# A change to a kernel

A Trainium2 kernel in raw Bass. Each change is traced through the code before it is run; then its result is given, and at the end why.

## The inputs

From the reference program:

~~~python
kernel_name = 'mk_cond_seq_d1_seqx_r2_45b632'
~~~

The reference program's inputs, by name, type and shape:

~~~text
x: float32 [2, 2048, 512]
cond_1024: float32 [2, 512]
L0_cond_Wqkv: float32 [512, 1536]
L0_cond_Wproj: float32 [512, 512]
L0_cond_bproj: float32 [512]
L0_cond_W1: float32 [512, 2048]
L0_cond_b1: float32 [2048]
L0_cond_W2: float32 [2048, 512]
L0_cond_b2: float32 [512]
L0_cond_g1: float32 [512]
L0_cond_be1: float32 [512]
L0_cond_g2: float32 [512]
L0_cond_be2: float32 [512]
L0_cond_Wada: float32 [512, 3072]
L0_cond_bada: float32 [3072]
~~~

## The kernel

This version passes the check below. Parts that the changes do not touch are left out, as marked.

~~~python
from contextlib import ExitStack
import concourse.bass as bass
from concourse import mybir
F32 = mybir.dt.float32
F32R = mybir.dt.float32r
BF16 = mybir.dt.bfloat16
ACT = mybir.ActivationFunctionType
ALU = mybir.AluOpType
AX = mybir.AxisListType
P = 128
BATCH, SEQ, D = 2, 2048, 512
HEADS, HD = 16, 32
HID = 4 * D
TOK = BATCH * SEQ
KT = D // P
HT = HID // P
CH = 512
NCH = TOK // CH
TT = CH // P
# ... lines 20 to 22 left out
QC = SEQ // CH
SCALE = float(HD) ** -0.5
EPS = 1e-5
# ... lines 26 to 28 left out
V_ROWS = 56
M_SHA, M_SCA, M_GTA, M_SHM, M_SCM, M_GTM = 0, 4, 8, 12, 16, 20
def raw(ap):
    return ap.bitcast(F32)
def terms(a_hi, a_lo, b_hi, b_lo):
    return ((a_hi, b_hi), (a_lo, b_hi), (a_hi, b_lo))
def await_count(eng, carrier, sem, value):
    eng.wait_ge(sem, value)
    eng.sem_inc(carrier, 1)
class Common:
    def __init__(self, nc, ctx):
        def sb(name, shape, dt=F32):
            return ctx.enter_context(nc.sbuf_tensor(name, shape, dt))
        def dram(name, shape):
            return nc.dram_tensor(name, shape, F32, kind="Internal").ap()
        self.ident = sb("ident", [P, P])
        self.mask_row = sb("mask_row", [P, CH], BF16)
        self.ones = sb("ones", [P, P])
        self.vcol = sb("vcol", [P, V_ROWS])
        self.cond_t = sb("cond_t", [P, KT, BATCH])
# ... lines 49 to 51 left out
        self.qk = dram("qk_scratch", (2, 2, D, TOK))
        self.v = dram("v_scratch", (TOK, D))
        self.m = dram("m_scratch", (QC, 2, GH * CH))
        self.o = dram("o_scratch", (NG, P, SEQ))
        self.x2 = dram("x2_scratch", (TOK, D))
        self.xm2 = dram("xm2_scratch", (D, TOK))
        self.gates = dram("gate_scratch", (2 * BATCH * KT, P))
        self.o_stored = [ctx.enter_context(nc.semaphore(f"b_o_stored{u}")) for u in range(2)]
        with ExitStack() as staged:
            self.xn = staged.enter_context(nc.sbuf_tensor("xn", [P, TT, D], F32))
            self.y32 = staged.enter_context(nc.sbuf_tensor("y32", [P, 2, CH], F32))
        self.gate = sb("gate", [P, 2, BATCH, D])
        self.gbias = sb("gbias", [P, BATCH, D])
class Early:
    MROW = GH * TT
    def __init__(self, nc, ctx):
        def sb(name, shape, dt=F32):
            return ctx.enter_context(nc.sbuf_tensor(name, shape, dt))
        def over(*parts):
            with ExitStack() as staged:
                return [staged.enter_context(nc.sbuf_tensor(name, shape, dt)) for name, shape, dt in parts]
# ... lines 73 to 79 stand in the diff
        at = over(*((n, [P, KT, D], F32) for n in ("under_p_hi0", "p_full0", "under_p_hi1", "p_full1", "under_o_hi0", "o_in0")))
        self.p_full, self.o_in = at[1:4:2], at[5]
        self.k_st = sb("k_st0", [P, GH, SEQ], F32R)
        self.qx_st = sb("qx_st", [P, 2, GH, CH], F32R)
        self.v_sb = sb("v_sb0", [P, KEYT, P])
        self.q_st = sb("q_st", [P, 2, GH, CH], F32R)
        self.part = sb("part", [P, 2, self.MROW, QC])
# ... lines 87 to 90 left out
class Sums:
    def __init__(self, plan, pooled):
        self.plan, self.pooled = plan, pooled
        self.adds, self.released, done = [], [], 0
        for s, (pos, kt) in enumerate(plan.steps):
# ... lines 96 to 105 left out
    def direct(self, s):
        pos, kt = self.plan.steps[s]
        return kt not in self.pooled[self.plan.order[pos]]
    def first_direct(self, s):
        pos, _ = self.plan.steps[s]
        return self.direct(s) and not any(self.direct(r) for r in range(s) if self.plan.steps[r][0] == pos)
    def first_add(self, s):
        pos, kt = self.plan.steps[s]
# ... lines 114 to 116 left out
class Plan:
    POOLED = {3: (0, 1, 2, 4, 5, 6, 8, 9, 10, 12), 2: (0, 1, 2, 4, 5, 6, 8, 9), 1: (0, 1, 2, 4), 0: ()}
    POOLED_LAST = {3: (0, 1, 2, 4, 5, 6, 8, 9, 10, 12), 2: (0, 1, 4, 7), 1: (), 0: ()}
    def __init__(self):
        self.order = list(range(QC))[::-1]
        self.steps = [(pos, kt) for pos, c in enumerate(self.order) for kt in range((c + 1) * TT)]
# ... lines 123 to 135 left out
        self.sums = {True: Sums(self, self.POOLED), False: Sums(self, self.POOLED_LAST)}
# ... lines 137 to 142 left out
        span, total, spent, at, passed = sum(weight.values()), sum(price), 0, 0, 0
        self.items, self.items_at = [], {b: [] for b in weight}
# ... lines 145 to 160 left out
        first = [i for d, i in self.items_at[1] if not d]
# ... lines 162 to 164 left out
        at = 0
        for b in range(2, self.NB + 2):
            until = len(rest) * min(b - 1, LAST - 1) // (LAST - 1)
            found = rest[at:until]
            at = until
# ... lines 170 to 189 left out
    def norm(self, it):
        return not isinstance(it, int) and it[0] == "norm"
    def diagonal(self, s):
        pos, kt = self.steps[s]
        return kt >= self.order[pos] * TT
    def mid(self, s):
        pos, kt = self.steps[s]
# ... lines 197 to 203 left out
    def queue(self, more):
        return self.items if more else self.tail
    def own_until(self):
        return max(b for b, found in self.tail_at.items() for _, i in found if not self.norm(self.tail[i]))
    def group(self, g, it):
        return g + (1 if not isinstance(it, int) and it[0] == 0 else 0)
    def through(self, pos, more=True):
# ... lines 211 to 214 left out
def newton_rstd(nc, dve, link, ve, sd, r, t):
    link(nc.vector.reciprocal(r, sd))
    link(nc.vector.tensor_tensor(t, r, r, ALU.mult))
    link(nc.vector.tensor_tensor(t, t, ve, ALU.mult))
    link(nc.vector.tensor_scalar(t, t, -0.5, 1.5, ALU.mult, ALU.add))
    link(nc.vector.tensor_tensor(r, r, t, ALU.mult))
def phase_qkv(nc, K, E, L, x, cond, wada, bada, vecs, wqkv):
    with ExitStack() as ctx:
        def sb(name, shape, dt=F32):
            return ctx.enter_context(nc.sbuf_tensor(name, shape, dt))
        def pb(name, shape):
# ... lines 226 to 235 stand in the diff
        vrow = sb("vrow", [V_ROWS, P])
        xm_hi = sb("xm_hi", [P, 2, KT, CH], F32R)
# ... lines 238 to 246 stand in the diff
        ve = sb("ve", [P, TT])
        sd = sb("sd", [P, TT])
        rstd = sb("rstd", [P, TT])
        tmp = sb("tmp", [P, TT])
        one_sc = sb("one_sc", [P, BATCH, KT])
        tp = [pb(f"tp{i}", [P, CH]) for i in range(2)]
        acc = [pb(f"acc{i}", [P, CH]) for i in range(4)]
        misc = pb("misc", [P, CH])
# ... lines 255 to 266 stand in the diff
        x_free = sem("a_x_free")
        var_ready = sem("a_var_ready")
        sd_ready = sem("a_sd_ready")
        xn_ready = sem("a_xn_ready")
        tp_ready = sem("a_tp_ready")
        tp_free = sem("a_tp_free")
        xm_ready = sem("a_xm_ready")
        acc_ready = sem("a_acc_ready")
        acc_free = sem("a_acc_free")
# ... lines 276 to 280 left out
        chain = sem("a_dve_chain")
        k_loaded = [sem(f"a_k_loaded{kc}") for kc in range(QC)]
        qx_loaded = [sem(f"a_qx_loaded{u}") for u in range(2)]
        q_loaded = sem("a_q_loaded")
        mod_loaded = sem("a_mod_loaded")
        mod_summed = sem("a_mod_summed")
# ... lines 287 to 293 left out
        held = sem("a_wait_carrier")
        held_dve = sem("a_dve_wait_carrier")
        block = ctx.enter_context(nc.Block())
        def part(w):
            return slice(w * D, (w + 1) * D)
        count = {}
        for n in (4, 5, 6):
# ... lines 301 to 306 stand in the diff
            return [(i // (KT * BATCH), i // BATCH % KT, i % BATCH) for i in range(4 * j, 4 * j + 4)]
        def opened(n, j):
            start = sum(c for at, c in count.items() if at < (n, j))
            return list(range(start, min(start + count[n, j], len(L.opening)) if (n, j) in count else len(L.opening) if n == NCH else start))
        def bank(i):
            return i % 2 if i < WIDE else (i - WIDE) % 4
        def values(n):
            return xs[:, 1, :, :] if n == NCH - 1 else st_v[:, :, :]
        def last_user(i):
# ... lines 316 to 334 stand in the diff
                    sp.dma_start(raw(dst[row * HD:(row + 1) * HD, pos, :, :]),
                                 K.qk[0, hl, 0:P, L.order[pos] * CH:(L.order[pos] + 1) * CH]
                                 .rearrange("(h r) n -> r h n", r=HD)).then_inc(loaded, 16)
            def load_k(kc):
                cols = slice(kc * CH, (kc + 1) * CH)
                for row, hl in enumerate((0, 1, 0)):
                    sp.dma_start(raw(E.k_st[row * HD:(row + 1) * HD, :, cols]),
                                 K.qk[1, hl, 0:P, cols].rearrange("(h r) n -> r h n", r=HD)).then_inc(k_loaded[kc], 16)
            for n in range(2, NCH):
                if n == NCH - 1:
                    sp.wait_ge(qk_stored[0], 32 * (QC + 1))
                    load_queries(0, E.qx_st, qx_loaded[0])
                sp.wait_ge(x_free, n - 1)
                load_x(n, n % 2)
# ... lines 349 to 355 stand in the diff
                if n == QC + 1:
                    sp.wait_ge(small_pe, 4)
                    sp.wait_ge(qk_stored[1], 32 * 2)
                    load_k(0)
                if n > QC:
                    sp.wait_ge(qk_stored[1], 32 * (n - QC + 2))
                    load_k(n - QC)
            load_queries(1, E.qx_st, qx_loaded[1])
            sp.wait_ge(small_dve, 4)
# ... lines 365 to 371 left out
            for hl, t in enumerate((E.m_hi, E.m_lo)):
                sp.dma_start(K.m[0, hl, :].rearrange("(r n) -> r n", n=P), raw(t[:, 0, :])).then_inc(m_stored, 16)
            sp.wait_ge(m_stored, 32)
            sp.dma_start(raw(E.q_st[3 * HD:3 * HD + 2, 0, :, :]),
# ... lines 376 to 379 left out
        def _(pool):
            nc.gpsimd.memset(K.ident[:, :], 0.0).then_inc(c_ready, 1)
            nc.gpsimd.memset(K.mask_row[:, :], 0.0).then_inc(c_ready, 1)
            nc.gpsimd.memset(K.ones[:, :], 1.0).then_inc(c_ready, 1)
            pool.wait_ge(c_ready, 3)
            nc.gpsimd.affine_select(out=K.ident[:, :], in_=K.ident[:, :], compare_op=ALU.not_equal, fill=1.0, base=0,
# ... lines 386 to 420 stand in the diff
            def body(n, u, more):
                if more:
                    std(n + 1)
                for j in range(2 * KT):
                    if j % KT == 0:
                        act.wait_ge(qk_stored[j // KT], 32 * (n + 1))
                    act.wait_ge(acc_ready, NT * n + j + 1 + 1)
                    nc.scalar.activation(st_hi[:, j // KT, j % KT, :], acc[j % 4][:, :], ACT.Copy).then_inc(hi_ready, 1)
# ... lines 429 to 434 left out
            def store_qk(n, half):
                act.wait_ge(acc_free, NT * n + KT * (half + 1) + 4)
                for part, st in enumerate((st_hi, st_lo)):
                    act.dma_start(K.qk[half, part, :, n * CH:(n + 1) * CH].rearrange("(t p) n -> p t n", p=P),
                                  raw(st[:, half, :, :])).then_inc(qk_stored[half], 16)
            for half in range(2):
                act.sem_inc(qk_stored[half], 32)
            act.sem_inc(v_stored, 16)
# ... lines 443 to 446 left out
        def _(dve):
            links = [0]
            def link(ins):
                links[0] += 1
                ins.then_inc(first_chain, 1)
                dve.wait_ge(first_chain, links[0])
# ... lines 453 to 483 stand in the diff
                                            ALU.subtract, ALU.mult).then_inc(xn_ready, 1)
                dve.wait_ge(xn_ready, TT * (n + 1))
                dve.sem_inc(x_free, 1)
            def modulate(n, u, t):
                b = n // (NCH // BATCH)
                dve.wait_ge(tp_ready, n * KT + t + 1 + 1)
                nc.vector.tensor_scalar(y32[:, t % 2, :], tp[t % 2][:, :], aff(b, 0, t), aff(b, 1, t),
                                        ALU.mult, ALU.add).then_inc(tp_free, 1)
                dve.wait_ge(tp_free, n * KT + t + 1 + 2)
                nc.vector.tensor_copy(xm_hi[:, u, t, :], y32[:, t % 2, :]).then_inc(xm_ready, 1)
                dve.wait_ge(xm_ready, 2 * (n * KT + t) + 1)
                nc.vector.tensor_tensor(xm_lo[:, u, t, :], y32[:, t % 2, :], raw(xm_hi[:, u, t, :]),
                                        ALU.subtract).then_inc(xm_ready, 1)
            def aff(b, which, t):
                return K.aff1[:, b, which, t:t + 1]
            def late_modulation():
                dve.wait_ge(small_pe, 4)
                ps = misc[:, 0:2 * (M1 - M0) * BATCH].rearrange("p (m b r) -> p b m r", b=BATCH, r=2)
                for b in range(BATCH):
                    link(nc.vector.tensor_tensor(K.mod[:, b, M0:M1], ps[:, b, :, 0], K.vcol[:, V_BADA + M0:V_BADA + M1], ALU.add))
                    link(nc.vector.tensor_scalar(one_sc[:, b, :], K.mod[:, b, M_SCM:M_SCM + KT], 1.0, None, ALU.add))
                    link(nc.vector.tensor_tensor(K.aff2[:, b, 0, :], one_sc[:, b, :], K.vcol[:, V_G2:V_G2 + KT], ALU.mult))
                    link(nc.vector.tensor_tensor(K.aff2[:, b, 1, :], one_sc[:, b, :], K.vcol[:, V_BE2:V_BE2 + KT], ALU.mult))
                    link(nc.vector.tensor_tensor(K.aff2[:, b, 1, :], K.aff2[:, b, 1, :], K.mod[:, b, M_SHM:M_SHM + KT], ALU.add))
# ... lines 508 to 529 stand in the diff
                                                raw(st_hi[:, j // KT, j % KT, :]), ALU.subtract).then_inc(acc_free, 1)
                    else:
                        dve.wait_ge(acc_ready, NT * n + j + 1 + 1)
                        if j == 2 * KT:
                            dve.wait_ge(v_stored, 16 * (n + 1))
                        ins = nc.vector.tensor_copy(values(n)[:, j - 2 * KT, :], acc[j % 4][:, :])
                        ins.then_inc(acc_free, 1)
                dve.wait_ge(acc_free, NT * (n + 1) + 4)
                dve.sem_inc(v_ready, 1)
            def item(i):
# ... lines 540 to 543 left out
                most = E.part[:, pos, h * TT + t, kc:kc + 1]
                if kc == L.order[pos]:
                    await_count(dve, held_dve, mx_ready, i + 1)
                    nc.vector.tensor_tensor_reduce(unused[:, bank(i), 0:w], src[:, 0:w], K.mask_row[:, CH - w:], 1.0, LOWEST,
                                                   ALU.add, ALU.max, most).then_inc(mx_free, 1)
# ... lines 549 to 551 left out
                if i == len(L.batch[0]) - 1:
                    dve.wait_ge(mx_free, i + 1)
                    nc.vector.tensor_reduce(E.mcol[:, 0, :], E.part[:, 0, :, :], AX.X, ALU.max).then_inc(mcol_ready, 1)
            def turned(i, m):
                dve.wait_ge(mx_ready, i + 1)
                nc.vector.tensor_scalar(E.m_hi[:, 0, :], m, -1.0, None, ALU.mult).then_inc(m_ready, 1)
                dve.wait_ge(m_ready, 1)
                nc.vector.scalar_tensor_tensor(out=E.m_lo[:, 0, :], in0=m, scalar=-1.0, in1=raw(E.m_hi[:, 0, :]),
                                               op0=ALU.mult, op1=ALU.subtract).then_inc(m_ready, 1)
                dve.wait_ge(m_ready, 2)
                dve.sem_inc(mx_free, 1)
# ... lines 563 to 605 stand in the diff
                    pe.wait_ge(xn_ready, TT * (n + 1))
# ... lines 607 to 620 stand in the diff
                            ops = terms(w_hi[:, t, cols], w_lo[:, t, cols], xm_hi[:, u, t, :], xm_lo[:, u, t, :])
                        else:
                            cols = slice((j - 2 * KT) * P, (j - 2 * KT + 1) * P)
                            ops = terms(xm_hi[:, u, t, cols], xm_lo[:, u, t, cols], w_hi[:, t, 2 * D:], w_lo[:, t, 2 * D:])
                        for k, (a, b) in enumerate(ops):
                            ins = nc.tensor.matmul(acc[j % 4][:, :], a, b, start=(t == 0 and k == 0),
                                                   stop=(t == KT - 1 and k == 2))
                        if t == KT - 1:
                            ins.then_inc(acc_ready, 1)
                        for i in opened(n, j)[t:t + 1]:
# ... lines 631 to 643 stand in the diff
                if at == 2 * ((M1 - M0) * BATCH - 1):
                    ins.then_inc(small_pe, 1)
            def item(i):
                it, out = L.opening[i], mx[bank(i)]
                if last_user(i) >= 0:
                    pe.wait_ge(mx_free, last_user(i) + 1)
                if i == 0:
                    pe.wait_ge(small_dve, 4)
                if i == WIDE:
                    pe.wait_ge(tp_free, KT * NCH + 2)
                if isinstance(it, int):
                    pe.wait_ge(mcol_ready, 1)
                    nc.tensor.transpose(out[0:E.MROW, 0:P], E.mcol[:, 0, :], K.ident[:, :]).then_inc(mx_ready, 1)
                    return
                pos, h, t, kc, w = it
                if i in (0, len(L.batch[0])):
                    pe.wait_ge(qx_loaded[pos], 48)
                if pos == 0 and h == t == 0:
# ... lines 662 to 668 stand in the diff
                item(i)
def phase_attention(nc, K, E, L, wproj, bproj):
    ROWS, MROWS = 3 * HD, 3 * HD + 2
    BUF = 5
    RING = 3
    SQ = 32
    PREPARE = L.own_until() + 1
    with ExitStack() as ctx:
        def sb(name, shape, dt=F32):
            return ctx.enter_context(nc.sbuf_tensor(name, shape, dt))
        def pb(name, shape):
            return ctx.enter_context(nc.psum_tensor(name, shape, F32))
        def sem(name):
            return ctx.enter_context(nc.semaphore(name))
# ... lines 683 to 693 left out
        part, mcol, m_hi, m_lo = E.part, E.mcol, E.m_hi, E.m_lo
# ... lines 695 to 699 left out
        k_loaded = [[sem(f"b_k_loaded{u}{kc}") for kc in range(QC)] for u in range(2)]
        v_loaded = [sem(f"b_v_loaded{u}") for u in range(2)]
# ... lines 702 to 730 left out
        held = sem("b_wait_carrier")
# ... lines 732 to 748 left out
        def ready_count(g, n, more=True):
# ... lines 750 to 759 left out
        def _(sp):
            def place(g):
                return g // (HEADS // GH), g % (HEADS // GH)
            def load_k(g, u, kc):
                b, gg = place(g)
                cols = slice(kc * CH, (kc + 1) * CH)
# ... lines 766 to 777 left out
            def load_v(g, u):
                b, gg = place(g)
                sp.dma_start(v_sb[u][:, :, :],
                             K.v[bass.ds(b * SEQ, SEQ), bass.ds(gg * P, P)].rearrange("(t p) d -> p t d", p=P)).then_inc(v_loaded[u], 16)
# ... lines 782 to 784 left out
            def store_m_load_q(g, pos):
                load_queries(g, pos, q_st, q_loaded)
                await_count(sp, held, m_ready, 2 * (QC * g + pos + 1))
                for hl, t in enumerate((m_hi, m_lo)):
                    sp.dma_start(K.m[pos, hl, :].rearrange("(r n) -> r n", n=P), raw(t[:, pos % 2, :])).then_inc(m_stored, 16)
# ... lines 790 to 863 left out
        def _(pool):
# ... lines 865 to 873 left out
            def add(g, s, more):
# ... lines 875 to 944 left out
        def _(dve):
# ... lines 946 to 965 left out
            def turn(g, ready, pos, bank):
                n = QC * g + pos
                dve.wait_ge(mx_ready, ready + 1)
                dve.wait_ge(m_stored, 32 * n + 32)
                m = bank[0:E.MROW, 0:P]
                nc.vector.tensor_scalar(m_hi[:, pos % 2, :], m, -1.0, None, ALU.mult).then_inc(m_ready, 1)
                dve.wait_ge(m_ready, 2 * n + 1)
                nc.vector.scalar_tensor_tensor(out=m_lo[:, pos % 2, :], in0=m, scalar=-1.0, in1=raw(m_hi[:, pos % 2, :]),
                                               op0=ALU.mult, op1=ALU.subtract).then_inc(m_ready, 1)
                dve.wait_ge(m_ready, 2 * n + 2)
                dve.sem_inc(mx_free, 1)
# ... lines 977 to 1013 left out
            def gate_weights():
                dve.wait_ge(gates_loaded, 16 * (1 + BATCH))
                dve.wait_ge(p_loaded, 16)
                for b in range(BATCH):
                    for t in range(KT):
                        ins = nc.vector.tensor_tensor(E.p_full[b][:, t, :], E.p_raw[:, t, :], K.gate[:, 0, b, :], ALU.mult)
# ... lines 1020 to 1027 left out
        def _(pe):
# ... lines 1029 to 1061 left out
            def product(g, u, s, more):
# ... lines 1063 to 1072 left out
                for h in range(GH):
                    rows = slice(h * HD, (h + 1) * HD)
                    ins = nc.tensor.matmul(o_ps[rows, m:], v_sb[u][:, kt, rows], prob[:, s % BUF, h, m:],
                                           start=(kt == 0), stop=end)
                if L.sums[more].direct(s):
# ... lines 1078 to 1080 left out
                    for h in range(GH):
                        ins = nc.tensor.matmul(r_ps[h * HD:(h + 1) * HD, m:], K.ones[:, 0:HD], prob[:, s % BUF, h, m:],
# ... lines 1083 to 1086 left out
            def total(g, s, pos, more):
# ... lines 1088 to 1093 left out
                for h in range(GH):
                    ins = nc.tensor.matmul(r_ps[h * HD:(h + 1) * HD, :], K.ones[:, 0:HD], psum_k[:, pos % 2, h, :],
# ... lines 1096 to 1116 left out
def phase_project(nc, K, E, x):
    with ExitStack() as ctx:
        def sb(name, shape, dt=F32):
            return ctx.enter_context(nc.sbuf_tensor(name, shape, dt))
        def pb(name, shape):
            return ctx.enter_context(nc.psum_tensor(name, shape, F32))
        def sem(name):
            return ctx.enter_context(nc.semaphore(name))
# ... lines 1125 to 1132 left out
        xs = sb("p_xs", [P, 2, TT, D])
        xn = sb("p_xn", [P, TT, D])
        y = sb("p_y", [P, 2, KT, CH])
        bst = sb("p_bst", [P, TT, 6])
        mv = sb("p_mv", [P, TT, 2])
        ve = sb("p_ve", [P, TT])
        sd = sb("p_sd", [P, TT])
        rstd = sb("p_rstd", [P, TT])
        tmp = sb("p_tmp", [P, TT])
        tp = [pb(f"p_tp{i}", [P, CH]) for i in range(2)]
        acc = [pb(f"p_acc{i}", [P, D]) for i in range(TT)]
        chain = sem("p_dve_chain")
        o_loaded = [sem(f"p_o_loaded{u}") for u in range(OB)]
        x_loaded = [sem(f"p_x_loaded{u}") for u in range(2)]
# ... lines 1147 to 1149 left out
        acc_ready = sem("p_acc_ready")
        x2_ready = sem("p_x2_ready")
        x2_stored = [sem(f"p_x2_stored{u}") for u in range(2)]
        var_ready = sem("p_var_ready")
        sd_ready = sem("p_sd_ready")
        xn_ready = sem("p_xn_ready")
        tp_ready = sem("p_tp_ready")
# ... lines 1157 to 1162 left out
        def _(sp):
            def load_o(n):
# ... lines 1165 to 1168 left out
                cols = slice((n % (NCH // BATCH)) * CH, (n % (NCH // BATCH) + 1) * CH)
                sp.dma_start(o_in[n % OB][:, :, :], K.o[b * KT:(b + 1) * KT, :, cols].rearrange("g p n -> p g n")).then_inc(o_loaded[n % OB], 16)
            def load_x(n):
                sp.dma_start(xs[:, n % 2, :, :], x[n * CH:(n + 1) * CH, :].rearrange("(t p) d -> p t d", p=P)).then_inc(x_loaded[n % 2], 16)
# ... lines 1173 to 1234 left out
        def _(dve):
            links = [0]
            def link(ins):
                links[0] += 1
                ins.then_inc(chain, 1)
                dve.wait_ge(chain, links[0])
# ... lines 1241 to 1245 left out
            def norm(n):
                for t in range(TT):
                    dve.wait_ge(x2_ready, TT * n + t + 1)
                    ins = nc.vector.bn_stats(bst[:, t, :], xs[:, n % 2, t, :])
                link(ins)
                for t in range(TT):
                    ins = nc.vector.bn_aggr(mv[:, t, :], bst[:, t, :])
                link(ins)
                nc.vector.tensor_scalar(ve[:, :], mv[:, :, 1], EPS, None, ALU.add).then_inc(var_ready, 1)
                dve.wait_ge(sd_ready, n + 1)
                newton_rstd(nc, dve, link, ve[:, :], sd[:, :], rstd[:, :], tmp[:, :])
                for t in range(TT):
                    nc.vector.tensor_scalar(xn[:, t, :], xs[:, n % 2, t, :], mv[:, t, 0:1], rstd[:, t:t + 1],
                                            ALU.subtract, ALU.mult).then_inc(xn_ready, 1)
            def modulate(n):
                if n >= 2:
                    dve.wait_ge(y_stored[n % 2], 16 * (n // 2))
                for t in range(KT):
                    dve.wait_ge(tp_ready, n * KT + t + 1)
                    nc.vector.tensor_scalar(y[:, n % 2, t, :], tp[t % 2][:, :], K.aff2[:, batch(n), 0, t:t + 1],
                                            K.aff2[:, batch(n), 1, t:t + 1], ALU.mult, ALU.add).then_inc(y_ready, 1)
# ... lines 1267 to 1276 left out
        def _(pe):
            def project(n, s):
# ... lines 1279 to 1281 left out
                cols = slice(s * P, (s + 1) * P)
                b = batch(n)
                for t in range(KT):
                    for k, (a, c) in enumerate(terms(o_hi[n % OB][:, t, cols], o_lo[n % OB][:, t, cols], E.p_hi[b][:, t, :], E.p_lo[b][:, t, :])):
                        ins = nc.tensor.matmul(acc[s][:, :], a, c, start=(t == 0 and k == 0), stop=(t == KT - 1 and k == 2))
                ins.then_inc(acc_ready, 1)
            def turn(n, t):
                pe.wait_ge(y_ready, n * KT + t + 1)
                if t == 0:
                    pe.wait_ge(xn_ready, TT * (n + 1))
                for s in range(TT):
                    ins = nc.tensor.transpose(tp[t % 2][:, s * P:(s + 1) * P], xn[:, s, t * P:(t + 1) * P], K.ident[:, :])
                ins.then_inc(tp_ready, 1)
# ... lines 1295 to 1303 left out
def phase_mlp(nc, K, w1, w2, b2, out):
    with ExitStack() as ctx:
        def sb(name, shape, dt=F32):
            return ctx.enter_context(nc.sbuf_tensor(name, shape, dt))
        def pb(name, shape):
            return ctx.enter_context(nc.psum_tensor(name, shape, F32))
        def sem(name):
            return ctx.enter_context(nc.semaphore(name))
# ... lines 1312 to 1324 left out
        xm_hi = sb("m_xm_hi", [P, KT, CH], F32R)
        xm_lo = sb("m_xm_lo", [P, KT, CH], F32R)
        xs = sb("m_xs", [P, TT, D])
# ... lines 1328 to 1332 left out
        acc = [pb(f"m_acc{i}", [P, D]) for i in range(TT)]
        b_loaded = sem("m_b_loaded")
        w_loaded = [sem(f"m_w_loaded{u}") for u in range(2)]
        w_hi_ready = sem("m_w_hi_ready")
        w_split = sem("m_w_split")
# ... lines 1338 to 1344 left out
        x_loaded = sem("m_x_loaded")
# ... lines 1346 to 1350 left out
        acc_ready = sem("m_acc_ready")
        acc_free = sem("m_acc_free")
        out_ready = sem("m_out_ready")
        out_stored = sem("m_out_stored")
        held = sem("m_wait_carrier")
# ... lines 1356 to 1362 left out
        def _(sp):
# ... lines 1364 to 1370 left out
            def load_x(n):
                sp.dma_start(xs[:, :, :], K.x2[bass.ds(n * CH, CH), :].rearrange("(t p) d -> p t d", p=P)).then_inc(x_loaded, 16)
# ... lines 1373 to 1486 left out
        def _(pe):
# ... lines 1488 to 1491 left out
            def multiply(n, j):
# ... lines 1493 to 1495 left out
                for s in range(TT):
                    if j == 0:
                        pe.wait_ge(acc_free, TT * n + s + 1)
                    cols = slice(s * P, (s + 1) * P)
# ... lines 1500 to 1526 left out
def build(nc, x, cond, wqkv, wproj, bproj, w1, b1, w2, b2, g1, be1, g2, be2, wada, bada, out, phases="abcd"):
    x = x.rearrange("b t d -> (b t) d")
    out = out.rearrange("b t d -> (b t) d")
    vecs = [(V_BADA, bada), (V_G1, g1), (V_BE1, be1), (V_G2, g2), (V_BE2, be2), (V_B1, b1)]
    with ExitStack() as ctx:
        K = Common(nc, ctx)
        with ExitStack() as early:
            E, L = Early(nc, early), Plan()
# ... lines 1535 to 1562 left out
~~~

## The check

Each version is built for the chip and then run in the instruction-level simulator with its race detector on. The run must end, and the outputs must be finite and agree with the reference within bounds. A version can fail by a data race, a semaphore race, a deadlock, NaN or inf, wrong values, a read of memory that it has not written, or a refusal by the build. The simulator fills memory that was never written with NaN and refuses most reads of bytes that still belong to an earlier tile.

## Change 1, to the kernel above

~~~diff
--- before.py
+++ after.py
@@ -73,7 +73,7 @@
         self.w_raw, self.ada, _, self.st_v, self.xs = over(
             ("w_raw", [P, KT, 3 * D], F32), ("ada", [P, KT, 2 * D], F32), ("rest_of_qx", [P, 4 * CH], F32),
             ("st_v", [P, TT, D], F32), ("xs", [P, 2, TT, D], F32))
-        self.mod_raw, self.mod_first = over(("mod_raw", [P, KT, KT, D], F32), ("mod_first", [P, KT, D], F32))
+        self.mod_raw, self.mod_acc = over(("mod_raw", [P, KT, KT, D], F32), ("mod_acc", [P, KT, BATCH, D], F32))
         at = over(*((f"{n}{b}", [P, KT, D], F32R) for b in range(BATCH) for n in ("p_hi", "p_lo")),
                   ("o_hi0", [P, KT, CH], F32R), ("o_lo0", [P, KT, CH], F32R), ("p_raw", [P, KT, D], F32))
         self.p_hi, self.p_lo, self.o_hi, self.o_lo, self.p_raw = at[0:4:2], at[1:4:2], at[4], at[5], at[6]
@@ -226,10 +226,9 @@
             return ctx.enter_context(nc.psum_tensor(name, shape, F32))
         def sem(name):
             return ctx.enter_context(nc.semaphore(name))
-        AHEAD = 5
         NT = 3 * D // P
         w_raw, ada, xs, xn, y32, st_v = E.w_raw, E.ada, E.xs, K.xn, K.y32, E.st_v
-        mod_raw, mod_first = E.mod_raw, E.mod_first
+        mod_raw, mod_acc = E.mod_raw, E.mod_acc
         M0, M1 = M_GTA, M_GTM + KT
         w_hi = sb("w_hi", [P, KT, 3 * D], F32R)
         w_lo = sb("w_lo", [P, KT, 3 * D], F32R)
@@ -238,9 +237,10 @@
         xm_lo = sb("xm_lo", [P, 2, KT, CH], F32R)
         st_hi = sb("st_hi", [P, 2, KT, CH], F32R)
         st_lo = sb("st_lo", [P, 2, KT, CH], F32R)
+        silu = sb("silu", [P, 2, KT * BATCH])
         gcol = sb("gcol", [P, 2, BATCH, KT])
         grow = sb("grow", [2 * BATCH * KT, P])
-        cnd = st_v[0:BATCH, 0:3, :]
+        cnd = st_v[0:BATCH, 0, :]
         unused = sb("a_unused", [P, 4, CH], BF16)
         bst = sb("bst", [P, TT, 6])
         mv = sb("mv", [P, TT, 2])
@@ -255,12 +255,13 @@
         mx = [misc, pb("a_mx", [P, CH])] + tp
         c_ready = sem("a_constants_ready")
         v_loaded = sem("a_vectors_loaded")
-        ada_loaded = sem("a_ada_loaded")
+        cond_loaded = sem("a_cond_loaded")
+        ada_loaded = [sem(f"a_ada_loaded{n}") for n in range(2)]
+        first_hi = sem("a_first_hi_ready")
         w_loaded = [sem(f"a_w_loaded_{n}") for n in "qkv"]
         w_hi_ready = sem("a_w_hi_ready")
         w_split = [sem(f"a_w_split_{n}") for n in "qkv"]
         silu_e = sem("a_silu_exp_ready")
-        silu_r = sem("a_silu_ready")
         small_pe = sem("a_small_pe")
         small_dve = sem("a_small_dve")
         x_loaded = [sem(f"a_x_loaded{u}") for u in range(2)]
@@ -301,6 +302,13 @@
             count.update({(n, j): 1 if 5 <= j < 9 else 3 for j in range(6 if n == 4 else 3, NT)})
         count.update({(7, j): 4 for j in range(1, NT)})
         WIDE = sum(c for (n, _), c in count.items() if n < 7)
+        def ahead(n):
+            return 5 if n else 7
+        sums = {(n, j): 3 for n in (1, 2) for j in (3, 4, 9, 10, 11)}
+        sums[2, 11] = 5
+        def summed(n, j):
+            start = sum(c for at, c in sums.items() if at < (n, j))
+            return range(start, start + sums.get((n, j), 0))
         def modulated(n, j):
             if n != 3 or j >= 2 * KT:
                 return []
@@ -316,19 +324,23 @@
             return max((k for k in range(i) if bank(k) == bank(i)), default=-1)
         @block.sync
         def _(sp):
-            sp.dma_start(cnd[:, 0, :], cond).then_inc(v_loaded, 16)
+            def load_ada(n):
+                cols = slice(n * D, (n + 1) * D)
+                sp.dma_start(ada[:, :, cols], wada[:, cols].rearrange("(t p) n -> p t n", p=P)).then_inc(ada_loaded[n], 16)
+            def load_w(w):
+                sp.dma_start(w_raw[:, :, part(w)], wqkv[:, part(w)].rearrange("(t p) n -> p t n", p=P)).then_inc(w_loaded[w], 16)
+            def load_x(n, u):
+                sp.dma_start(xs[:, u, :, :], x[n * CH:(n + 1) * CH, :].rearrange("(t p) d -> p t d", p=P)).then_inc(x_loaded[u], 16)
+            sp.dma_start(cnd, cond).then_inc(cond_loaded, 16)
+            load_ada(0)
+            load_w(0)
+            load_x(0, 0)
             for at, v in vecs:
                 n = v.shape[0] // P
                 sp.dma_start(vrow[at:at + n, :], v.rearrange("(t p) -> t p", p=P)).then_inc(v_loaded, 16)
-            sp.dma_start(ada[:, :, :], wada[:, 0:2 * D].rearrange("(t p) n -> p t n", p=P)).then_inc(ada_loaded, 16)
-            def load_x(n, u):
-                sp.dma_start(xs[:, u, :, :], x[n * CH:(n + 1) * CH, :].rearrange("(t p) d -> p t d", p=P)).then_inc(x_loaded[u], 16)
-            load_x(0, 0)
-            sp.wait_ge(ada_loaded, 16)
-            for w in range(3):
-                if w == 1:
-                    sp.wait_ge(w_loaded[0], 16)
-                sp.dma_start(w_raw[:, :, part(w)], wqkv[:, part(w)].rearrange("(t p) n -> p t n", p=P)).then_inc(w_loaded[w], 16)
+            load_ada(1)
+            load_w(1)
+            load_w(2)
             load_x(1, 1)
             def load_queries(pos, dst, loaded):
                 for row, hl in enumerate((0, 0, 1)):
@@ -349,7 +361,7 @@
                 if n == 2:
                     sp.wait_ge(small_pe, 3)
                     for w in range(3):
-                        sp.wait_ge(w_split[w], 1)
+                        sp.wait_ge(w_split[w], KT if w else 1)
                     for m in range(KT):
                         cols = slice(M0 * P + m * D, M0 * P + (m + 1) * D)
                         sp.dma_start(mod_raw[:, m, :, :], wada[:, cols].rearrange("(t p) n -> p t n", p=P)).then_inc(mod_loaded, 16)
@@ -386,35 +398,28 @@
                                     pattern=[[-1, P]], channel_multiplier=1).then_inc(c_ready, 1)
             nc.gpsimd.affine_select(out=K.mask_row[:, CH - P:], in_=K.mask_row[:, CH - P:], compare_op=ALU.is_ge, fill=NEG,
                                     base=0, pattern=[[-1, P]], channel_multiplier=1).then_inc(c_ready, 1)
-            pool.wait_ge(w_hi_ready, 2)
-            nc.gpsimd.tensor_tensor(w_lo[:, :, part(1)], w_raw[:, :, part(1)], raw(w_hi[:, :, part(1)]), ALU.subtract).then_inc(w_split[1], 1)
-            pool.wait_ge(w_split[1], 1)
-            pool.wait_ge(mod_loaded, 16 * KT)
-            steps = [0]
-            def step(ins):
-                steps[0] += 1
-                ins.then_inc(mod_summed, 1)
-                pool.wait_ge(mod_summed, steps[0])
-            for m in range(KT):
-                w, first = mod_raw[:, m, :, :], mod_first[:, :, :]
-                c = [K.cond_t[:, :, b:b + 1].broadcast_to([P, KT, D]) for b in range(BATCH)]
-                step(nc.gpsimd.tensor_tensor(first, w, c[0], ALU.mult))
-                step(nc.gpsimd.tensor_tensor(w, w, c[1], ALU.mult))
-                for t in (first, w):
-                    step(nc.gpsimd.tensor_tensor(t[:, 0:2, :], t[:, 0:2, :], t[:, 2:4, :], ALU.add))
-                step(nc.gpsimd.tensor_tensor(w[:, 0, :], w[:, 0, :], w[:, 1, :], ALU.add))
-                step(nc.gpsimd.tensor_tensor(w[:, 1, :], first[:, 0, :], first[:, 1, :], ALU.add))
+            pool.wait_ge(w_hi_ready, 3)
+            pool.wait_ge(tp_free, 1 + 2)
+            for w in (1, 2):
+                for t in range(KT):
+                    nc.gpsimd.tensor_tensor(w_lo[:, t, part(w)], w_raw[:, t, part(w)], raw(w_hi[:, t, part(w)]), ALU.subtract).then_inc(w_split[w], 1)
             pool.wait_ge(small_pe, 4)
             nc.gpsimd.memset(raw(E.k_st[3 * HD:3 * HD + 2, :, :]), 1.0).then_inc(c_ready, 1)
         @block.scalar
         def _(act):
-            act.wait_ge(v_loaded, 16 * (1 + len(vecs)))
-            nc.scalar.activation(cnd[:, 1, :], cnd[:, 0, :], ACT.Exp, scale=-1.0).then_inc(silu_e, 1)
+            def w_high(w):
+                act.wait_ge(w_loaded[w], 16)
+                nc.scalar.activation(w_hi[:, :, part(w)], w_raw[:, :, part(w)], ACT.Copy).then_inc(w_hi_ready, 1)
+            act.wait_ge(small_pe, 1)
+            nc.scalar.activation(silu[:, 0, :], misc[:, 64:64 + KT * BATCH], ACT.Exp, scale=-1.0).then_inc(silu_e, 1)
+            w_high(0)
             act.wait_ge(var_ready, 1)
             nc.scalar.activation(sd[:, :], ve[:, :], ACT.Sqrt).then_inc(sd_ready, 1)
-            for w in range(3):
-                act.wait_ge(w_loaded[w], 16)
-                nc.scalar.activation(w_hi[:, :, part(w)], w_raw[:, :, part(w)], ACT.Copy).then_inc(w_hi_ready, 1)
+            for w in (1, 2):
+                w_high(w)
+            for t in range(KT):
+                act.wait_ge(tp_free, t + 1 + 2)
+                nc.scalar.activation(xm_hi[:, 0, t, :], y32[:, t % 2, :], ACT.Copy).then_inc(first_hi, 1)
             def std(n):
                 act.wait_ge(var_ready, n + 1)
                 nc.scalar.activation(sd[:, :], ve[:, :], ACT.Sqrt).then_inc(sd_ready, 1)
@@ -453,31 +458,32 @@
             dve.sem_inc(tp_free, 2)
             dve.sem_inc(acc_free, 4)
             dve.wait_ge(silu_e, 1)
-            link(nc.vector.tensor_scalar(cnd[:, 2, :], cnd[:, 1, :], 1.0, None, ALU.add))
-            link(nc.vector.reciprocal(cnd[:, 1, :], cnd[:, 2, :]))
-            nc.vector.tensor_tensor(cnd[:, 2, :], cnd[:, 1, :], cnd[:, 0, :], ALU.mult).then_inc(silu_r, 1)
-            dve.wait_ge(small_pe, 1)
+            link(nc.vector.tensor_scalar(silu[:, 0, :], silu[:, 0, :], 1.0, None, ALU.add))
+            link(nc.vector.reciprocal(silu[:, 1, :], silu[:, 0, :]))
+            nc.vector.tensor_tensor(K.cond_t[:, :, :].rearrange("p t b -> p (t b)"), misc[:, 64:64 + KT * BATCH],
+                                    silu[:, 1, :], ALU.mult).then_inc(small_dve, 1)
+            dve.wait_ge(small_pe, 2)
             nc.vector.tensor_copy(K.vcol[:, :], misc[:, 0:V_ROWS]).then_inc(small_dve, 1)
-            dve.wait_ge(small_pe, 2)
-            nc.vector.tensor_copy(K.cond_t[:, :, :], misc[:, 64:64 + KT * BATCH].rearrange("p (t b) -> p t b", b=BATCH)).then_inc(small_dve, 1)
             CHAINS = 7
+            def lk(n, k, ins):
+                ins.then_inc(chain, 1)
+                dve.wait_ge(chain, n * CHAINS + k)
+            def statistics(n, u):
+                dve.wait_ge(x_loaded[u], (n // 2) * 16 + 16)
+                for t in range(TT):
+                    ins = nc.vector.bn_stats(bst[:, t, :], xs[:, u, t, :])
+                lk(n, 1, ins)
+                for t in range(TT):
+                    ins = nc.vector.bn_aggr(mv[:, t, :], bst[:, t, :])
+                lk(n, 2, ins)
+                nc.vector.tensor_scalar(ve[:, :], mv[:, :, 1], EPS, None, ALU.add).then_inc(var_ready, 1)
             def norm(n, u):
-                at = [0]
-                def lk(ins):
+                at = [2]
+                def link_next(ins):
                     at[0] += 1
-                    ins.then_inc(chain, 1)
-                    dve.wait_ge(chain, n * CHAINS + at[0])
-                dve.wait_ge(x_loaded[u], (n // 2) * 16 + 16)
-                for t in range(TT - 1):
-                    nc.vector.bn_stats(bst[:, t, :], xs[:, u, t, :])
-                lk(nc.vector.bn_stats(bst[:, TT - 1, :], xs[:, u, TT - 1, :]))
-                dve.sem_inc(held, 1)
-                for t in range(TT - 1):
-                    nc.vector.bn_aggr(mv[:, t, :], bst[:, t, :])
-                lk(nc.vector.bn_aggr(mv[:, TT - 1, :], bst[:, TT - 1, :]))
-                nc.vector.tensor_scalar(ve[:, :], mv[:, :, 1], EPS, None, ALU.add).then_inc(var_ready, 1)
+                    lk(n, at[0], ins)
                 dve.wait_ge(sd_ready, n + 1)
-                newton_rstd(nc, dve, lk, ve[:, :], sd[:, :], rstd[:, :], tmp[:, :])
+                newton_rstd(nc, dve, link_next, ve[:, :], sd[:, :], rstd[:, :], tmp[:, :])
                 dve.wait_ge(tp_ready, n * KT + 1)
                 for t in range(TT):
                     nc.vector.tensor_scalar(xn[:, t, :], xs[:, u, t, :], mv[:, t, 0:1], rstd[:, t:t + 1],
@@ -508,22 +514,38 @@
                 for which, m in enumerate((M_GTA, M_GTM)):
                     link(nc.vector.tensor_copy(gcol[:, which, :, :], K.mod[:, :, m:m + KT]))
                 dve.sem_inc(small_dve, 1)
+            def modulation_sum(i):
+                m, t, b = i // (KT * BATCH), i // BATCH % KT, i % BATCH
+                acc_of, w, c = mod_acc[:, m, b, :], mod_raw[:, m, t, :], K.cond_t[:, t, b:b + 1]
+                if i == 0:
+                    dve.wait_ge(mod_loaded, 16 * KT)
+                if t == 0:
+                    nc.vector.tensor_scalar(acc_of, w, c, None, ALU.mult).then_inc(mod_summed, 1)
+                else:
+                    dve.wait_ge(mod_summed, i - BATCH + 1)
+                    nc.vector.scalar_tensor_tensor(out=acc_of, in0=w, scalar=c, in1=acc_of, op0=ALU.mult, op1=ALU.add).then_inc(mod_summed, 1)
             def gate_rows():
                 dve.wait_ge(small_pe, 5)
                 nc.vector.tensor_copy(grow[:, :], misc[0:2 * BATCH * KT, 0:P]).then_inc(small_dve, 1)
             def body(n, u, more):
                 if more:
-                    norm(n + 1, 1 - u)
+                    statistics(n + 1, 1 - u)
+                    if n:
+                        norm(n + 1, 1 - u)
                     dve.wait_ge(acc_ready, NT * n + 1)
                 for j in range(NT):
+                    if (n, j) == (0, KT):
+                        norm(1, 1)
                     if (n, j) == (QC, 0):
                         late_modulation()
-                    if (n, j) == (QC, 3):
+                    if (n, j) == (QC, 5):
                         gate_rows()
+                    for i in summed(n, j):
+                        modulation_sum(i)
                     for i in opened(n, j):
                         item(i)
-                    if more and 0 <= j - AHEAD < KT:
-                        modulate(n + 1, 1 - u, j - AHEAD)
+                    if more and 0 <= j - ahead(n) < KT:
+                        modulate(n + 1, 1 - u, j - ahead(n))
                     if j < 2 * KT:
                         dve.wait_ge(hi_ready, 2 * KT * n + j + 1)
                         nc.vector.tensor_tensor(st_lo[:, j // KT, j % KT, :], acc[j % 4][:, :],
@@ -563,43 +585,54 @@
             def w_low(w):
                 dve.wait_ge(w_hi_ready, w + 1)
                 nc.vector.tensor_tensor(w_lo[:, :, part(w)], w_raw[:, :, part(w)], raw(w_hi[:, :, part(w)]), ALU.subtract).then_inc(w_split[w], 1)
-            norm(0, 0)
-            w_low(0)
-            dve.wait_ge(small_dve, 1)
-            dve.wait_ge(small_pe, 3)
-            mod_ps = misc[:, 128:128 + 8 * BATCH].rearrange("p (m b) -> p b m", b=BATCH)
-            for b in range(BATCH):
+            def columns(b):
+                mod_ps = misc[:, 128:128 + 8 * BATCH].rearrange("p (m b) -> p b m", b=BATCH)
                 link(nc.vector.tensor_tensor(K.mod[:, b, 0:8], mod_ps[:, b, :], K.vcol[:, V_BADA:V_BADA + 8], ALU.add))
                 link(nc.vector.tensor_scalar(one_sc[:, b, :], K.mod[:, b, M_SCA:M_SCA + KT], 1.0, None, ALU.add))
                 link(nc.vector.tensor_tensor(K.aff1[:, b, 0, :], one_sc[:, b, :], K.vcol[:, V_G1:V_G1 + KT], ALU.mult))
                 link(nc.vector.tensor_tensor(K.aff1[:, b, 1, :], one_sc[:, b, :], K.vcol[:, V_BE1:V_BE1 + KT], ALU.mult))
                 link(nc.vector.tensor_tensor(K.aff1[:, b, 1, :], K.aff1[:, b, 1, :], K.mod[:, b, M_SHA:M_SHA + KT], ALU.add))
+            def first_y(t):
+                dve.wait_ge(tp_ready, t + 1 + 1)
+                nc.vector.tensor_scalar(y32[:, t % 2, :], tp[t % 2][:, :], aff(0, 0, t), aff(0, 1, t),
+                                        ALU.mult, ALU.add).then_inc(tp_free, 1)
+            def first_low(t):
+                dve.wait_ge(first_hi, t + 1)
+                nc.vector.tensor_tensor(xm_lo[:, 0, t, :], y32[:, t % 2, :], raw(xm_hi[:, 0, t, :]), ALU.subtract).then_inc(xm_ready, 2)
+            w_low(0)
+            statistics(0, 0)
+            norm(0, 0)
+            dve.wait_ge(small_dve, 2)
+            dve.wait_ge(small_pe, 3)
+            columns(0)
+            first_y(0)
             for t in range(KT):
-                modulate(0, 0, t)
-            w_low(2)
+                if t + 1 < KT:
+                    first_y(t + 1)
+                first_low(t)
+            columns(1)
             all_chunks(body)
             for i in opened(NCH, 0):
                 item(i)
         @block.tensor
         def _(pe):
             pe.wait_ge(c_ready, 5)
-            pe.wait_ge(v_loaded, 16 * (1 + len(vecs)))
+            pe.sem_inc(tp_ready, 1)
+            pe.sem_inc(acc_ready, 1)
+            pe.wait_ge(cond_loaded, 16)
+            for t in range(KT):
+                ins = nc.tensor.transpose(misc[:, 64 + t * BATCH:64 + (t + 1) * BATCH], cnd[:, t * P:(t + 1) * P], K.ident[0:BATCH, 0:BATCH])
+            ins.then_inc(small_pe, 1)
+            pe.wait_ge(v_loaded, 16 * len(vecs))
             nc.tensor.transpose(misc[:, 0:V_ROWS], vrow[:, :], K.ident[0:V_ROWS, 0:V_ROWS]).then_inc(small_pe, 1)
-            pe.wait_ge(silu_r, 1)
             pe.wait_ge(small_dve, 1)
-            for t in range(KT):
-                ins = nc.tensor.transpose(misc[:, 64 + t * BATCH:64 + (t + 1) * BATCH], cnd[:, 2, t * P:(t + 1) * P],
-                                          K.ident[0:BATCH, 0:BATCH])
-            ins.then_inc(small_pe, 1)
-            pe.wait_ge(small_dve, 2)
-            pe.wait_ge(ada_loaded, 16)
             for m in range(8):
+                if m % KT == 0:
+                    pe.wait_ge(ada_loaded[m // KT], 16)
                 for t in range(KT):
                     ins = nc.tensor.matmul(misc[:, 128 + m * BATCH:128 + (m + 1) * BATCH], ada[:, t, m * P:(m + 1) * P],
                                            K.cond_t[:, t, :], start=(t == 0), stop=(t == KT - 1))
             ins.then_inc(small_pe, 1)
-            pe.sem_inc(tp_ready, 1)
-            pe.sem_inc(acc_ready, 1)
             def turn(n, t):
                 pe.wait_ge(tp_free, n * KT + t + 1)
                 if t == 0:
@@ -607,14 +640,29 @@
                 for s in range(TT):
                     ins = nc.tensor.transpose(tp[t % 2][:, s * P:(s + 1) * P], xn[:, s, t * P:(t + 1) * P], K.ident[:, :])
                 ins.then_inc(tp_ready, 1)
+            def first_tiles():
+                pe.wait_ge(acc_free, KT)
+                pe.wait_ge(w_split[0], 1)
+                for t in range(KT):
+                    pe.wait_ge(xm_ready, 2 * (t + 1))
+                    for j in range(KT):
+                        cols = slice(j * P, (j + 1) * P)
+                        for k, (a, b) in enumerate(terms(w_hi[:, t, cols], w_lo[:, t, cols], xm_hi[:, 0, t, :], xm_lo[:, 0, t, :])):
+                            ins = nc.tensor.matmul(acc[j][:, :], a, b, start=(t == 0 and k == 0), stop=(t == KT - 1 and k == 2))
+                        if t == KT - 1:
+                            ins.then_inc(acc_ready, 1)
+                    if t + 2 < KT:
+                        turn(0, t + 2)
             def body(n, u, more):
+                if n == 0:
+                    first_tiles()
                 pe.wait_ge(xm_ready, 2 * KT * (n + 1))
-                for j in range(NT):
-                    if more and 0 <= j - AHEAD < KT:
-                        turn(n + 1, j - AHEAD)
+                for j in range(0 if n else KT, NT):
+                    if more and 0 <= j - ahead(n) < KT:
+                        turn(n + 1, j - ahead(n))
                     pe.wait_ge(acc_free, NT * n + j + 1)
                     if j % KT == 0:
-                        pe.wait_ge(w_split[j // KT], 1)
+                        pe.wait_ge(w_split[j // KT], KT if j >= KT else 1)
                     for t in range(KT):
                         if j < 2 * KT:
                             cols = slice(j * P, (j + 1) * P)
@@ -631,13 +679,13 @@
                             item(i)
                         for at in modulated(n, j)[t:t + 1]:
                             modulation(*at)
-                    if (n, j) == (QC, 1):
+                    if (n, j) == (QC, 3):
                         pe.wait_ge(small_dve, 3)
                         nc.tensor.transpose(misc[0:2 * BATCH * KT, 0:P], gcol[:, :, :, :].rearrange("p w b t -> p (w b t)"),
                                             K.ident[:, :]).then_inc(small_pe, 1)
             def modulation(m, part_of, b):
                 if m == part_of == b == 0:
-                    pe.wait_ge(mod_summed, 6 * KT)
+                    pe.wait_ge(mod_summed, KT * KT * BATCH)
                 at = 2 * ((m * KT + part_of) * BATCH + b)
                 ins = nc.tensor.matmul(misc[:, at:at + 2], mod_raw[:, m, 1 - b, part_of * P:(part_of + 1) * P], K.ones[:, 0:2],
                                        start=True, stop=True)
@@ -662,7 +710,7 @@
                     pe.wait_ge(k_loaded[kc], 48)
                 nc.tensor.matmul(out[:, 0:w], E.qx_st[0:3 * HD, pos, h, t * P:(t + 1) * P],
                                  E.k_st[0:3 * HD, h, kc * CH:kc * CH + w], start=True, stop=True).then_inc(mx_ready, 1)
-            for t in range(KT):
+            for t in range(2):
                 turn(0, t)
             all_chunks(body)
             for i in opened(NCH, 0):
~~~

### Trace

1. The hunks, in order.
 - `mod_first` (8 KiB a partition) becomes `mod_acc` [P, KT, BATCH, D] (16 KiB).
 - `AHEAD` goes; `mod_acc` is aliased locally.
 - `silu` [P, 2, 8] is new; `cnd` shrinks to one row set of `st_v`.
 - Semaphores: `cond_loaded`, two `ada_loaded`, `first_hi`; `silu_r` goes.
 - `ahead`, `sums`, `summed` are new.
 - SP loads are reordered; the n == 2 wait becomes `w_split[w]` of KT for w = 1, 2.
 - Pool drops the modulation sums and splits w_lo for k and v.
 - ACT takes silu from `misc` and the first `xm_hi` copies.
 - DVE: silu, `statistics`/`norm` split, `modulation_sum`, changed body places, a first-chunk pipeline.
 - PE: setup order, `first_tiles`, body from KT at n = 0, gcol transpose at (4, 3), `mod_summed` target 32, two initial turns.

2. Does the larger `mod_acc` land on live bytes? The list is w_raw 24 KiB, ada 16, rest_of_qx 8, st_v 8, xs 16. mod_raw covers 0–32 and mod_acc 32–48, so it stops where st_v begins. The old tenant is ada, last read by PE before `small_pe` 3, which DVE awaited. The next tenant, qx_st, is loaded at n = 7; SP has waited `small_pe` 4 at n = 5, which follows `mod_summed` 32. Closed.

3. Loads into mod_raw: SP waits `small_pe` 3, `w_split[0]` 1, and `w_split[1]`, `w_split[2]` of 4. Pool issues four increments on each of these two. Its gates are `w_hi_ready` 3 and `tp_free` 3, the latter from 2 plus `first_y(0)`. Every reader of w_raw is covered. DVE does not need mod_loaded until (1, 3), and SP's n = 2 trip needs only x_free 1 besides. No cycle.

4. Setup arithmetic: raw cond is transposed into misc[:, 64:72] at columns 64 + 2t + b. ACT forms exp(-x), DVE adds 1, inverts and multiplies by x into `cond_t` flattened as (t b). The layouts agree; each DVE tensor input pair has at most one PSUM tensor. `small_dve` is 1 for cond_t, 2 for vcol, 3 for late modulation, 4 for gate rows.

5. Is `misc` shared safely in setup? ACT reads misc[:, 64:72] after `small_pe` 1; PE then writes misc[:, 0:56] behind only `v_loaded`. Later PE waits `small_dve` 1 and writes columns 128 up, while DVE may be copying `misc[:, 0:V_ROWS]` after `small_pe` 2. The old code had PE wait for `small_dve` 1 and 2 there, with those numbers covering both copies. The columns are disjoint, so no byte is raced, but the bank is one. The Trainium skill, on its PSUM page, says a TensorE write beside another engine's read in one bank and quadrant is a collision even at disjoint columns. This stays open as a chip hazard; whether the detector reports disjoint columns cannot be read from the code.

6. First chunk. `tp_ready` starts at 1 and turns 0 and 1 bring it to 3. `first_y(0)` needs 2, `first_y(1)` needs 3. ACT copies each tile on `tp_free` 3, 4, 5, 6. `first_low(t)` waits `first_hi` t + 1 and adds 2 to xm_ready. PE at t = 0 waits xm_ready 2, multiplies, then turn(0, 2) needs tp_free 3 and lifts tp_ready to 4. `first_y(2)` needs 4, so overwriting y32 slot 0 follows both ACT's copy and `first_low(0)`. The same holds for t = 3 with xm_ready 4. At the end tp_free is 6, xm_ready 8, tp_ready 5.

7. `first_tiles` opens four separate acc banks after `acc_free` 4; each t adds three terms, start only at t = 0, and acc_ready reaches 5. Body 0 resumes at j = 4 with acc_free 5 and w_split[1] of 4, then w_split[2] of 4 at j = 8. `norm(1, 1)` at j = 4 needs tp_ready 5 and sd_ready 2; ACT's std(1) opens its body. Turns and modulations of chunk 1 run at j = 7 to 10. modulate(1, 0) waits tp_free 7 and xm_ready 9, matching step 6. Closed.

8. Statistics chain: two links plus five in newton make CHAINS = 7, so chunk n uses 7n + 1 to 7n + 7. Statistics(1) overwrites ve and mv after xn_ready 4 was awaited in norm(0). Closed.

9. `modulation_sum`: n = 1 gives 5 × 3 = 15; n = 2 gives 4 × 3 + 5 = 17, total 32. For i = 0, m, t, b are 0, 0, 0, a fresh write. For i = 2, t = 1, the wait is mod_summed 1, the count of instruction 0, same accumulator. For i = 31, m = 3, t = 3, b = 1, the wait is 30, covering instruction 29. The sums are right and land in `mod_acc[:, m, b, :]`. mod_raw is never written here.

10. Who reads mod_acc? PE waits `pe.wait_ge(mod_summed, KT * KT * BATCH)`, 32, reached. Its operand is the unchanged `mod_raw[:, m, 1 - b, part_of * P:(part_of + 1) * P]`. The removed Pool code left the batch 1 sum in w[:, 0, :] and batch 0 in w[:, 1, :], which explains 1 - b. That code is gone. For m = 0, part 0, b = 0 PE now reads mod_raw[:, 0, 1, 0:128], raw wada rows 128–255, and against `K.ones` yields a plain column sum of those 128 rows. It carries no silu(cond) factor and omits the other 384 rows. For b = 1 it takes rows 0–127. All modulation columns from M_GTA to M_GTM + 3 are affected.

11. Do these values reach the output? `late_modulation` adds bada and stores K.mod[:, b, M0:M1]; aff2 comes from M_SCM and M_SHM, gcol from M_GTA and M_GTM. K.gate multiplies p_raw in `gate_weights`, and aff2 scales the MLP input. The values are finite, since mod_raw is fully loaded, and wrong in every token. The read itself is ordered through mod_loaded, DVE and mod_summed, so it is no race.

12. Remaining places: late_modulation at (4, 0) raises small_dve to 3; PE transposes gcol after j = 3, and gate_rows at (4, 5) raises it to 4. Item 0 opens at (4, 6) and waits 4. No cycle.

13. Weighing: the stale operand of step 10 is certain on every schedule and gives finite wrong gates and affine terms. The shared-bank overlap of step 5 would come earlier if reported, but it touches no common bytes. The forecast is wrong values.

Verdict before the run: it gives wrong values (chance of passing: 2 in 100).

### Result

The version failed with a data race.

~~~text
PsumBankConflict: PSUM bank conflict (core 0): PE WRITE(misc) and the earlier Activation READ(misc) both use PSUM bank 6, partitions 0-31, and nothing orders them: the earlier instruction is Activation instruction #1 and engine PE is only synchronized with Activation instructions through #0.
Prior Instruction I-153 : ACT Activation wait:S[a_small_pe]>=1 out=[dt.float32@silu_set:[[16, 128], [1, 8]]] in=[dt.float32@misc_set+64:[[512, 128], [1, 8]], 0, -1, 0] func=ActivationFunctionType.Exp  update:S[a_silu_exp_ready]++1
Current Instruction I-1400 :  PE Matmult wait:S[a_vectors_loaded]>=96 out=[dt.float32@misc_set:[[512, 128], [1, 56]]] in=[dt.float32@ident_set:[[128, 56], [1, 56]], dt.float32@vrow_set:[[128, 56], [1, 128]]] start_tensor_calc=True stop_tensor_calc=True is_transpose=True tile_size=(64, 128) tile_position=(0, 0)  update:S[a_small_pe]++1
~~~

## Trying a fix

Step 5 found this: I-1400 is the `vrow` transpose, behind only `v_loaded` 96, and I-153 is the `silu` Exp reading `misc` in bank 6. It needs `small_dve` 1; the matmuls after it need 2, for the `K.vcol` copy. Step 10's stale operand must become `mod_acc`.

~~~diff
--- before.py
+++ after.py
@@ -625,6 +625,7 @@
             ins.then_inc(small_pe, 1)
             pe.wait_ge(v_loaded, 16 * len(vecs))
+            pe.wait_ge(small_dve, 1)
             nc.tensor.transpose(misc[:, 0:V_ROWS], vrow[:, :], K.ident[0:V_ROWS, 0:V_ROWS]).then_inc(small_pe, 1)
-            pe.wait_ge(small_dve, 1)
+            pe.wait_ge(small_dve, 2)
             for m in range(8):
                 if m % KT == 0:
@@ -688,5 +689,5 @@
                     pe.wait_ge(mod_summed, KT * KT * BATCH)
                 at = 2 * ((m * KT + part_of) * BATCH + b)
-                ins = nc.tensor.matmul(misc[:, at:at + 2], mod_raw[:, m, 1 - b, part_of * P:(part_of + 1) * P], K.ones[:, 0:2],
+                ins = nc.tensor.matmul(misc[:, at:at + 2], mod_acc[:, m, b, part_of * P:(part_of + 1) * P], K.ones[:, 0:2],
                                        start=True, stop=True)
                 if at == 2 * ((M1 - M0) * BATCH - 1):
~~~

`small_dve` 1 follows `silu_e` 1, so it covers the reads of `misc` by ACT and DVE; 2 covers the `K.vcol` copy. Neither closes a cycle: the first needs only `small_pe` 1, the second only 2. `mod_acc[:, m, b, :]` is the sum that DVE forms, complete at `mod_summed` 32, and its bytes are reused only after `small_pe` 4. The remaining risk is a hidden ordering fault in the new first-chunk pipeline or in a left-out line; the recounted totals agree, so a pass is likely. Chance of passing: 83 in 100.

The patched version passed the check.

The pass confirms that the patched version meets the check; it was not run on a chip. The patch cures the conflict by ordering the accesses. It gives up an overlap: the `vrow` transpose now waits for the whole silu product, and the modulation matmuls for the `K.vcol` copy. No run tested either wait or the `mod_acc` operand alone, so none is proven by itself. The printed lines show no further place to mend.

## Why change 1 failed

The Trainium skill's PSUM page decides: a TensorE write and another engine's read in one bank and quadrant must be ordered, disjoint columns or not. Before the change Exp read `cnd` in SBUF, and PE waited for `small_dve` 1 and 2 before its next writes to `misc`. A chip would be harmed when the accesses overlap in time: the page gives `PSUM_COLLISION` and wrong reads.

The trace in hindsight. Step 5 quoted the missing order, "PE then writes misc[:, 0:56] behind only `v_loaded`", but left it open with "whether the detector reports disjoint columns cannot be read from the code". Step 13 set it aside because it "touches no common bytes". The page that step 5 cites makes the unit bank × quadrant, so the ordering was already wrong there, early in setup.

Step 5 also missed a pair of the same kind: DVE's product, which reads `misc[:, 64:64 + KT * BATCH]`, against that transpose. The patched version orders it by the same `small_dve` 1.

Steps 9 and 10 hold: the sums go to `mod_acc` while PE reads `mod_raw[:, m, 1 - b, ...]`. That is a second fault by the code, reached later. No run showed its wrong values, since the patched version already reads `mod_acc[:, m, b, ...]`.

To carry over. When a change moves an engine's read into a PSUM bank that PE keeps writing, look for waits, direct or through another engine, that bring that read's completion back to PE before its next write to the same bank in a quadrant that the read uses, whatever the columns.
